# A change to a kernel

A Trainium2 kernel in raw Bass. Each change is traced through the code before it is run; then its result is given, and at the end why.

## The inputs

From the reference program:

~~~python
kernel_name = 'mk_decoder_postln_d1_seqx_r4_9bbc1a'
~~~

The reference program's inputs, by name, type and shape:

~~~text
x: float32 [8, 256, 512]
ctx_512: float32 [8, 256, 128]
L0_attn_Wq: float32 [512, 512]
L0_attn_Wk: float32 [512, 128]
L0_attn_Wv: float32 [512, 128]
L0_attn_Wo: float32 [512, 512]
L0_xattn_Wq: float32 [512, 512]
L0_xattn_Wkv_expand: float32 [1024, 128]
L0_xattn_Wout: float32 [512, 512]
L0_ffn_amp_w: float32 [512, 512]
L0_ffn_amp_b: float32 [512]
L0_ffn_ph_w: float32 [512, 512]
L0_ffn_ph_b: float32 [512]
L0_ffn_ent_w: float32 [2, 512, 2048]
L0_ffn_ent_b: float32 [2, 2048]
L0_ffn_ent_pw: float32 [2, 2048, 512]
L0_ffn_ent_pb: float32 [2, 512]
L0_ffn_path_w: float32 [2, 2, 512, 512]
L0_ffn_path_b: float32 [2, 2, 512]
L0_ffn_phase: float32 [2, 2, 512]
L0_ffn_ln3_g: float32 [2, 512]
L0_ffn_ln3_b: float32 [2, 512]
L0_ffn_ln4_g: float32 [2, 512]
L0_ffn_ln4_b: float32 [2, 512]
~~~

## The kernel

This version passes the check below. Parts that the changes do not touch are left out, as marked.

~~~python
from contextlib import ExitStack
import concourse.bass as bass
from concourse import mybir
F32 = mybir.dt.float32
F32R = mybir.dt.float32r
BF16 = mybir.dt.bfloat16
ALU = mybir.AluOpType
ACT = mybir.ActivationFunctionType
AX = mybir.AxisListType
P = 128
B, S, D = 8, 256, 512
L = 128
NH, HD = 16, 32
NKV = 4
KT = D // P
TT = S // P
# ... lines 17 to 22 left out
NB = B * S // (BT * P)
# ... lines 24 to 30 left out
KV = NKV * HD
# ... lines 32 to 41 left out
class Plan:
# ... lines 43 to 49 left out
    def after(self, it=0):
# ... lines 51 to 65 left out
        bank, k = self.at[name]
# ... lines 67 to 86 left out
def wait_alone(eng, sem, value, s_passed):
    eng.wait_ge(sem, value)
    eng.sem_inc(s_passed, 1)
# ... lines 90 to 95 left out
def build(nc, A):
    with ExitStack() as whole:
        def sem(name):
            return whole.enter_context(nc.semaphore(name))
        def sb(ctx, name, shape, dt=F32):
            return ctx.enter_context(nc.sbuf_tensor(name, shape, dt))
        banks = [whole.enter_context(nc.psum_tensor(f"bank{i}", [P, 512], F32)) for i in range(8)]
# ... lines 103 to 107 left out
        s_const, s_passed = sem("s_const"), sem("s_passed")
        with ExitStack() as ctx:
            attention_phase(nc, ctx, sb, sem, A, banks, zone, zone_raw, xb0, ident, s_const, s_passed)
        with ExitStack() as ctx:
            ffn_phase(nc, ctx, sb, sem, A, banks, zone, xb0, ident, s_passed)
class Turn:
    def __init__(self, before, own, after, base, r=None, stride=0):
        self.before, self.own, self.after = before, own, after
        self.base, self.r, self.stride = base, r, stride
        self.par = base % 2
        self.unit, self.units = 0, 0
    def lin(self, per, off=0):
        const = per * self.base + off
        return const if self.r is None else self.r * (per * self.stride) + const
    def groups(self, first, per=1, off=0):
        return self.lin(per * NG, per * (first + 1) + off)
    def steps(self):
        return NG if self.own else 2
    def copied_by_scalar(self):
        return (0,) if self.own == "self" else (0, 1)
    def scored(self, i):
        return self.own is not None
    def turned(self, i):
        return i > 0 if self.before is None else (self.own is not None or i == 0)
    def closed(self, i):
        return i > 1 if self.before is None else (self.own is not None or i < 2)
    def group_kind(self, i):
        return self.own if i >= 0 else self.before
    def fillers(self, i):
        own, after = self.own, self.after
# ... lines 138 to 170 stand in the diff
        n = self.unit
        for j, slot in enumerate(out):
            told = []
            for name in slot:
                if name != U:
                    told.append(name)
                    continue
                told.append(("fu", n))
                row = {1: n // 4 * 2 + 3, 3: n // 4 * 2 + 4}.get(n % 4, NL * ET)
                if row < NL * ET:
                    told.append(("sp", row))
                n += 1
            out[j] = told
        self.units = n - self.unit
        return out[i]
    def products(self):
        return [item for i in range(self.steps()) for item in self.fillers(i) if item[0] not in NO_PRODUCT]
NO_PRODUCT = ("sp", "gs")
PROLOGUE = [("sk", 0), ("sq", 0), ("sq", 1)]
SPLIT = ("sk", "sq", "ck", "cq", "x1t")
STACKED = ("sk", "sq", "ck", "cq")
P_BANKS = (3, 4)
T_BANKS, O_BANK = (5, 6), 7
class Products:
    def __init__(self, full, drained, s_hi):
        self.full, self.drained, self.s_hi = full, drained, s_hi
# ... lines 197 to 220 left out
    def tile(self, t, name, banks):
        return banks[P_BANKS[self.bank(t, name)]]
# ... lines 223 to 238 left out
def attention_phase(nc, ctx, sb, sem, A, banks, zone, zone_raw, acc, ident, s_const, s_passed):
# ... lines 240 to 244 left out
    xT_raw = raw[:, 1, :, :].rearrange("p z (k s) -> p (z k) s", s=S)
# ... lines 246 to 249 left out
    xT = sb(ctx, "xT", [P, 2, 2, KT, S], F32R)
    ctx_raw = sb(ctx, "ctx_raw", [P, S])
    ctxT = sb(ctx, "ctxT", [P, 2, S], F32R)
    stage = sb(ctx, "stage", [P, HG, 2, S], F32R)
    kstage = sb(ctx, "kstage", [P, 2, 2 * S], F32R)
    K3 = 3 * HD
    q3 = sb(ctx, "q3", [P, NG, HG, S], F32R)
    k3 = sb(ctx, "k3", [P, NG // 2, HG, 2, S], F32R)
    sv = sb(ctx, "sv", [P, 2, TT, KV])
    bias_sums = [bias_sum[:, :], sv[:, :, :, :].rearrange("p b t k -> p (b t k)")]
    cv = sb(ctx, "cv", [P, TT, D])
    PW = S // 2 + S
    UNITS = "ABC"
# ... lines 263 to 268 left out
    rT = sb(ctx, "rT", [P, 2, S])
    o32 = sb(ctx, "o32", [P, 2, S])
    oT = sb(ctx, "oT", [P, 2, 2, NG, S], F32R)
# ... lines 272 to 277 left out
    mask = sb(ctx, "mask", [P, S])
# ... lines 279 to 285 left out
    s_pb, s_pbm, s_pbst = sem("s_pb"), sem("s_pbm"), sem("s_pbst")
# ... lines 287 to 296 left out
    s_O, s_rT, s_o = sem("s_O"), sem("s_rT"), sem("s_o")
# ... lines 298 to 300 left out
    pr = Products([sem("s1_full0"), sem("s1_full1")], [sem("s1_drained0"), sem("s1_drained1")], sem("s1_hi"))
# ... lines 302 to 314 left out
    for ts in ([first], selfs, [last_self], [first_cross], *([t] for t in crosses), [last_cross], [flush]):
        for t in ts:
            if len(ts) == 2:
                t.r, t.rounds, t.stride = 0, ROUNDS, 2
            t.unit = unit_at
            t.fillers(0)
            unit_at += t.units
            for i in range(t.steps()):
                unit_turn.update({name[1]: t for name in t.fillers(i) if name[0] == "fu"})
        pr.turn(ts)
    assert unit_at == 2 * ET * NL
    def every_turn(eng, body):
        body(first)
        with eng.Fori(0, ROUNDS) as r:
            for t in selfs:
                t.r = r
                body(t)
        body(last_self)
        body(first_cross)
        for t in crosses:
            body(t)
        body(last_cross)
        body(flush)
    U = len(UNITS)
    raw_at, w_raw = 0, {}
    tiles = zone[:, :].rearrange("p (k h z d) -> p k h z d", k=4, h=2, z=2)
    gates = zone[:, :].rearrange("p (h c) -> p h c", h=2)
    for n, width in (("w_k", KT * KV), ("w_q", KT * D), ("w_v", KT * KV), ("w_o", KT * D)):
        w_raw[n] = zone_raw[:, raw_at:raw_at + width]
        raw_at += width
# ... lines 345 to 355 stand in the diff
                   for c in range(0, w_raw[n].shape[1], D)]
    CROSS_PIECES = [("w_ckv", 0, OFF_CKV)] + [("w_cq", c, OFF_CQ + c * D) for c in range(KT)] + [("w_ckv", 1, OFF_CKV + D)] + \
                   [("w_cout", c, OFF_COUT + c * D) for c in range(KT)]
    KEYS, QUERIES, VALUES, OUTPUTS = 1, 1 + KT, 2 + KT, 2 + 2 * KT
    C_KEYS, C_QUERIES, C_VALUES, C_OUTPUTS = OUTPUTS + 1, OUTPUTS + 1 + KT, OUTPUTS + 2 + KT, OUTPUTS + 2 + 2 * KT
    def split_at(t, i, early):
# ... lines 362 to 369 stand in the diff
    with nc.Block() as block:
        @block.sync
        def _(q):
            xT_of = A["xT"].rearrange("(k p) (b s) -> b p k s", p=P, b=B)
            ctx_of = A["ctxT"].rearrange("p (b s) -> b p s", b=B)
            x_of, x1_of, x2_of = (A[n].rearrange("b (t p) d -> b p t d", p=P) for n in ("x", "x1", "x2"))
            def load_weights(n):
                k = w_raw[n].shape[1] // A[n].shape[1]
                q.dma_start(w_raw[n].rearrange("p (k n) -> p k n", k=k), A[n].rearrange("(k p) n -> p k n", p=P)).then_inc(s_wraw[n], 16)
            def load_piece(n):
                name, k, _ = CROSS_PIECES[n]
                if n >= PARKED + 2:
                    wait_alone(q, s_wlo, OUTPUTS + n - 2 + 1, s_passed)
                src = A[name][:, k * D:(k + 1) * D] if name == "w_ckv" else A[name][k * P:(k + 1) * P, :]
                home, s_home, _ = piece_home(n)
                q.dma_start(home, src).then_inc(s_home, 16)
            def load_row(row):
                if row >= RR:
                    wait_alone(q, s_flo, row - RR + 1, s_passed)
                    wait_alone(q, s_fb, row - RR + 1, s_passed)
                l, kt = divmod(row, ET)
                for z, n in enumerate(("ent_wT", "ent_pw")):
                    q.dma_start(raw[:, row % RR, z, :], A[n][l, kt * P:(kt + 1) * P, :]).then_inc(s_fraw[row % RR], 16)
            def load_gate(g):
                if g < GR:
                    wait_alone(q, s_flo, NL * ET, s_passed)
# ... lines 396 to 423 left out
            def store(t):
                wait_alone(q, s_norm, t.lin(TT), s_passed)
                to = x1_of[t.lin(1, -1)] if t.before == "self" else x2_of[t.lin(1, -1 - B)]
                q.dma_start(to, xres[:, :, :]).then_inc(s_xo, 16)
                wait_alone(q, s_xo, t.lin(16), s_passed)
            def stack_q(t, name, n):
# ... lines 430 to 432 left out
                if n.base > 0:
                    wait_alone(q, s_S, n.lin(U * NG, U * (i + 1 - NG)), s_passed)
                for row, part in enumerate((0, 1, 0)):
                    q.dma_start(q3[row:K3:3, i, :, :].bitcast(F32), stage[:, i, part, :].bitcast(F32)).then_inc(s_qst[i], 16)
            def stack_k(t, name, n):
                kind, i = name
                pr.wait_drained(q, t, name)
                q.sem_inc(s_passed, 1)
                if kind == "sk" and n.base > 1:
                    wait_alone(q, s_S, n.lin(U * NG, -U * NG), s_passed)
                if kind == "ck":
                    wait_alone(q, s_S, n.lin(U * NG, U * (2 * i + 2 - NG)), s_passed)
                for row, part in enumerate((0, 0, 1)):
                    rows = slice(row, K3, 3)
                    if kind == "sk":
                        q.dma_start(k3[rows, n.par, :, 1, :].bitcast(F32), kstage[:, part, 0:S].bitcast(F32)).then_inc(s_kst, 16)
                    else:
                        q.dma_start(k3[rows, i, :, :, :].rearrange("p j g s -> p j (g s)").bitcast(F32), kstage[:, part, :].bitcast(F32)).then_inc(s_kst, 16)
            def next_turn(t):
                return Turn(None, None, None, t.base + 1, t.r, t.stride)
            def stack(t, name):
                n = t if name[0] in ("sq", "cq") and name[1] >= 2 else next_turn(t)
                if name[0] in ("sk", "ck"):
                    stack_k(t, name, n)
                elif name[0] in ("sq", "cq"):
                    stack_q(t, name, n)
            for name in PROLOGUE:
                stack(pro, name)
            def body(t):
                if t is first:
# ... lines 463 to 469 stand in the diff
                        pr.wait_full(q, last_self, ("x1t", TT - 1))
                        q.sem_inc(s_passed, 1)
                    else:
                        wait_alone(q, s_wlo, C_OUTPUTS, s_passed)
                    q.dma_start(x1b[:, :, :], x1_of[t.lin(1, 1 - B)]).then_inc(s_x1, 16)
                if t.own == "cross" and t.after == "cross":
                    wait_alone(q, s_cs, t.lin(1, 1 - B), s_passed)
                    q.dma_start(ctx_raw[:, :], ctx_of[t.lin(1, 1 - B)]).then_inc(s_ctx, 16)
                def between(i):
                    if i == 0 and t.after == "self" and t is not first:
                        wait_alone(q, s_xs, t.lin(1, 1), s_passed)
                        q.dma_start(xT_raw, xT_of[t.lin(1, 1)]).then_inc(s_xT, 16)
                    if i == 0 and t.before:
                        src = x_of[t.lin(1, -1)] if t.before == "self" else x1_of[t.lin(1, -1 - B)]
                        q.dma_start(xres[:, :, :], src).then_inc(s_x, 16)
                    if i == 0 and t is first:
                        load_weights("w_o")
                        q.dma_start(ctx_raw[:, :], ctx_of[0]).then_inc(s_ctx, 16)
                        q.dma_start(eb[:, :].rearrange("p (l k) -> p l k", l=NL), A["ent_b"].rearrange("l p k -> p l k")).then_inc(s_eb, 16)
                        wait_alone(q, s_mod, MOD_LINKS, s_passed)
                        q.dma_start(A["mod"].rearrange("(n p) -> n p", p=P), wave16).then_inc(s_modst, 16)
                    if i == 1 and t is first:
                        wait_alone(q, s_modst, 16, s_passed)
# ... lines 493 to 511 stand in the diff
                    if t is first_cross and i in (1, 2):
                        if i == 1:
                            pr.wait_full(q, t, ("x1t", TT - 1))
                            q.sem_inc(s_passed, 1)
                        load_piece(PARKED + 2 * i - 2)
                        load_piece(PARKED + 2 * i - 1)
                    if t in crosses[:-1] and i == 2:
                        pr.wait_full(q, t, ("x1t", TT - 1))
                        q.sem_inc(s_passed, 1)
                        q.dma_start(x1b[:, :, :], x1_of[t.lin(1, 2 - B)]).then_inc(s_x1, 16)
                    if t is last_cross and i == 0:
                        for g in range(GR):
                            load_gate(g)
                    if t is last_cross and i == 1:
                        for m in range(KT):
                            wait_alone(q, s_fd[m], 16 * NL, s_passed)
                        q.dma_start(acc[:, :, :], A["x2"].rearrange("(n b) (t p) d -> n p (b t) d", p=P, b=BT // TT)[0]).then_inc(s_xb0, 16)
                for i in range(t.steps()):
                    for name in t.fillers(i):
                        if name[0] == "sp":
                            if name[1] == 0:
                                store_path(t)
                                wait_alone(q, s_pst, 16 * B, s_passed)
                            if name[1] + RR - 1 < NL * ET:
                                load_row(name[1] + RR - 1)
                        elif name[0] == "gs":
# ... lines 538 to 547 left out
                if t.before:
# ... lines 549 to 551 left out
        def _(g):
# ... lines 553 to 558 left out
            g.affine_select(out=mask[:, P:S], in_=mask[:, P:S], compare_op=ALU.is_ge, fill=MASKED, base=0,
# ... lines 560 to 571 left out
            def body(t):
                def copies(i):
                    n = t.groups(i)
# ... lines 575 to 577 left out
                def split_output(i):
                    n = t.groups(i)
                    wait_alone(g, s_o, n, s_passed)
                    par = t.par if i >= 0 else 1 - t.par
                    split(oT[:, par, 0, i % NG, :], oT[:, par, 1, i % NG, :], o32[:, i % 2, :], s_oh, s_os, n)
                def split_x():
                    wait_alone(g, s_xT, t.lin(16, 32), s_passed)
                    split(xT[:, 1 - t.par, 0, :, :], xT[:, 1 - t.par, 1, :, :], xT_raw, s_xh, s_xs, t.lin(1, 1), parts=KT)
                def split_ctx():
                    if t.own == "cross":
                        pr.wait_full(g, t, ("cv", TT - 1))
# ... lines 589 to 613 left out
                    if t is first:
                        g.wait_ge(s_modb, 16)
                    for w in range(NP):
                        for c in halves:
                            ins = g.tensor_tensor(pair[:, w, c], pair[:, w, c], modb[:, NP * t.par + w, c], ALU.mult)
                    ins.then_inc(s_pm, 1)
                    wait_alone(g, s_pm, t.lin(1, 1), s_passed)
                    for c in halves:
                        ins = g.tensor_tensor(pair[:, 0, c], pair[:, 0, c], pair[:, 1, c], ALU.add)
                    ins.then_inc(s_pc, 1)
                def path_bias(l):
                    g.wait_ge(s_pb, 16)
                    for n in range(NP * l, NP * (l + 1)):
                        for c in halves:
                            ins = g.tensor_tensor(acc[:, n, c], acc[:, n, c], modb[:, n, c], ALU.mult)
                    ins.then_inc(s_pbm, 1)
                    g.wait_ge(s_pbm, 2 * l + 1)
                    for c in halves:
                        ins = g.tensor_tensor(acc[:, NP * l, c], acc[:, NP * l, c], acc[:, NP * l + 1, c], ALU.add)
                    ins.then_inc(s_pbm, 1)
                for i in range(t.steps()):
                    if t.turned(i):
                        copies(i - 1)
                    if t.closed(i):
                        split_output(i - 2)
                    if t.own == "self" and i == (2 if t is last_self else 3):
# ... lines 640 to 645 stand in the diff
                        elif name[0] == "sp":
# ... lines 647 to 654 stand in the diff
        @block.scalar
        def _(s):
            def weights(first, last):
                for n in range(first, last):
                    if n < OUTPUTS:
                        name, off, src = SELF_PIECES[n]
                        s.wait_ge(s_wraw[name], 16)
                    else:
                        m = n - OUTPUTS
                        off, (src, s_home, value) = CROSS_PIECES[m][2], piece_home(m)
                        s.wait_ge(s_home, value)
                    s.activation(W[:, 0, off:off + D], src, ACT.Copy).then_inc(s_whi, 1)
            def hi(t, name, out, scale=1.0):
                pr.wait_full(s, t, name)
                src = pr.tile(t, name, banks)[:, 0:512 if len(out.shape) == 3 else out.shape[1]]
                if len(out.shape) == 3:
                    src = src.rearrange("p (k s) -> p k s", k=KT)
                s.activation(out, src, ACT.Copy, scale=scale).then_inc(pr.s_hi, 1)
            def values(t, name, out):
                pr.wait_full(s, t, name)
                pr.drain(t, name, s.activation(out, pr.tile(t, name, banks)[:, 0:out.shape[1]], ACT.Copy))
            def projection(t, name):
                kind, i = name
                if kind in ("sq", "cq"):
                    uses = t.lin(LOADS, LOADS if i < 2 else 0)
                    if t.base > 0 or (i < 2 and t.base == 0):
                        s.wait_ge(s_qst[i], uses)
                    hi(t, name, stage[:, i, 0, :], SCALE)
                elif kind == "sk":
                    if t.base >= 0:
                        s.wait_ge(s_kst, t.lin(LOADS, LOADS))
                    hi(t, name, kstage[:, 0, 0:S])
                elif kind == "ck":
                    s.wait_ge(s_kst, t.lin(2 * LOADS, LOADS * (B + i) - 2 * LOADS * (B - 1)))
                    hi(t, name, kstage[:, 0, :])
                elif kind == "x1t":
                    hi(t, name, xT[:, 1 - t.par, 0, :, i * P:(i + 1) * P])
                elif kind == "sv":
                    values(t, name, sv[:, t.par, i, :])
                elif kind == "cv":
                    values(t, name, cv[:, i, :])
                elif kind == "sp":
                    row_hi(i)
                elif kind == "gs":
# ... lines 699 to 701 left out
                    s.activation(gates[:, 0, i * D:(i + 1) * D], gate_raw[:, i % GR, :], ACT.Copy).then_inc(s_ghi, 1)
            def row_hi(row):
                if row == 0:
                    s.wait_ge(s_wlo, OUTPUTS)
                if row == 2:
                    s.wait_ge(s_wlo, OUTPUTS + PARKED)
# ... lines 708 to 712 left out
                s.activation(tiles[:, row % 4, 0, :, :], raw[:, row % RR, :, :], ACT.Copy).then_inc(s_fhi, 1)
# ... lines 714 to 716 left out
            s.activation(xT[:, 0, 0, :, :], xT_raw, ACT.Copy).then_inc(s_x0, 1)
            weights(0, QUERIES)
            for name in PROLOGUE:
                projection(pro, name)
            weights(QUERIES, VALUES)
            def body(t):
                def step(i):
                    def exponentials(u):
                        if t.turned(i):
                            s.wait_ge(s_T, t.groups(i - 2, U, u + 1))
                        s.wait_ge(s_max, t.groups(i - 1, U, u + 1))
                        heads = range(HG) if u == 0 else range(2 * (u - 1), 2 * u)
                        width, qt = (P, 0) if u == 0 else (S, 1)
                        for c, j in enumerate(heads):
                            ins = s.activation(prob[:, u, c * width:(c + 1) * width], banks[u][:, c * width:(c + 1) * width], ACT.Exp,
                                               scale=-1.0, bias=nmax[:, i % 2, qt, j:j + 1], accum_out=den[:, i % 2, qt, j:j + 1])
                        ins.then_inc(s_exp, 1)
                    def copy(u):
                        s.wait_ge(s_T, t.groups(i - 2, U, u + 1))
                        bank = banks[T_BANKS[(U * (i - 1) + u) % 2]]
                        if u == 0:
                            if t.closed(i):
                                s.wait_ge(s_O, t.groups(i - 2))
                            out, src = probT[:, :, 0:P], bank[:, :].rearrange("p (j q) -> p j q", j=HG)
                        else:
                            out, src = probT[:, 2 * (u - 1):2 * u, P:PW], bank[:, :].rearrange("p (j q) -> p j q", j=2)
                        s.activation(out, src, ACT.Copy).then_inc(s_cp[u], 1)
                    for u in range(U):
                        if u in t.copied_by_scalar() and t.turned(i):
# ... lines 746 to 751 stand in the diff
                    for name in t.fillers(i):
                        projection(t, name)
                    if t is first_cross and i == 2:
                        pr.wait_full(s, t, ("wo", TT - 1))
                    weights(*split_at(t, i, False))
            every_turn(s, body)
        @block.vector
        def _(v):
            def weights(first, last):
                for n in range(first, last):
                    if n < OUTPUTS:
                        _, off, src = SELF_PIECES[n]
                    else:
                        off, src = CROSS_PIECES[n - OUTPUTS][2], piece_home(n - OUTPUTS)[0]
                    v.wait_ge(s_whi, n + 1)
                    v.tensor_tensor(W[:, 1, off:off + D], src, W[:, 0, off:off + D].bitcast(F32), ALU.subtract).then_inc(s_wlo, 1)
            def lo(t, name, hi, out, scale=1.0):
                pr.wait_hi(v, t, name)
                src = pr.tile(t, name, banks)[:, 0:512 if len(out.shape) == 3 else out.shape[1]]
                if len(out.shape) == 3:
                    src = src.rearrange("p (k s) -> p k s", k=KT)
                pr.drain(t, name, v.scalar_tensor_tensor(out, src, scale, hi.bitcast(F32), ALU.mult, ALU.subtract))
            def projection(t, name):
                kind, i = name
                if kind in ("sq", "cq"):
                    lo(t, name, stage[:, i, 0, :], stage[:, i, 1, :], SCALE)
                elif kind == "sk":
                    lo(t, name, kstage[:, 0, 0:S], kstage[:, 1, 0:S])
                elif kind == "ck":
                    lo(t, name, kstage[:, 0, :], kstage[:, 1, :])
                elif kind == "x1t":
                    x1T = xT[:, 1 - t.par, :, :, i * P:(i + 1) * P]
                    lo(t, name, x1T[:, 0, :, :], x1T[:, 1, :, :])
                elif kind == "sp":
# ... lines 786 to 800 left out
            def add_unit(t, name):
# ... lines 802 to 804 left out
                if chunk == 0:
# ... lines 806 to 809 left out
                    ins = v.tensor_copy(acc[:, m, :], pr.tile(t, name, banks)[:, :])
                else:
                    pr.wait_drained(v, unit_turn[n - KT], ("fu", n - KT))
                    ins = v.tensor_tensor(acc[:, m, :], pr.tile(t, name, banks)[:, :], acc[:, m, :], ALU.add)
# ... lines 814 to 826 left out
                link(v.scalar_tensor_tensor(wave16, turns16, -c, wave16, ALU.mult, ALU.add))
            link(v.tensor_scalar(wave16, wave16, PI / 4, 3.1415925, ALU.add, ALU.min))
            link(v.tensor_scalar(wave16, wave16, -3.1415925, None, ALU.max))
            v.wait_ge(s_sin, 1)
            link(v.tensor_scalar(wave16, wave16, 2 ** 0.5, None, ALU.mult))
            v.wait_ge(s_x0, 1)
            v.tensor_tensor(xT[:, 0, 1, :, :], xT_raw, xT[:, 0, 0, :, :].bitcast(F32), ALU.subtract).then_inc(s_xs, 1)
            weights(0, QUERIES)
            for name in PROLOGUE:
                projection(pro, name)
            weights(QUERIES, VALUES)
            def body(t):
                def maxima(i, u):
                    wait_alone(v, s_S, t.groups(i - 1, U, u + 1), s_passed)
                    width, qt = (P, 0) if u == 0 else (S, 1)
                    for c, j in enumerate(range(HG) if u == 0 else range(2 * (u - 1), 2 * u)):
                        scored = banks[u][:, c * width:(c + 1) * width]
                        ins = v.tensor_tensor_reduce(scored, scored, mask[:, S - width:S], scale=-1.0, scalar=3e38, op0=ALU.add, op1=ALU.min,
                                                     accum_out=nmax[:, i % 2, qt, j:j + 1])
                    ins.then_inc(s_max, 1)
                def probT_tile(i, u):
                    v.wait_ge(s_T, t.groups(i - 1, U, u + 1))
                    bank = banks[T_BANKS[(U * i + u) % 2]]
                    v.tensor_copy(probT[:, 2 * (u - 1):2 * u, P:PW], bank[:, :].rearrange("p (j q) -> p j q", j=2)).then_inc(s_cp[u], 1)
                def reciprocals(i):
                    v.wait_ge(s_exp, t.groups(i, U))
# ... lines 853 to 861 stand in the diff
                    v.tensor_tensor(o32[:, i % 2, :], bank[:, 0:S], rT[:, i % 2, :], ALU.mult).then_inc(s_o, 1)
                def step(i):
                    for u in range(U):
                        if t.scored(i):
# ... lines 866 to 872 stand in the diff
                def add_and_measure(name):
                    kind, i = name
                    n = t.lin(TT, i + 1 - TT)
                    pr.wait_full(v, t, name)
                    v.wait_ge(s_x, t.lin(16))
                    ins = v.tensor_tensor(xres[:, i, :], pr.tile(t, name, banks)[:, :], xres[:, i, :], ALU.add)
                    pr.drain(t, name, ins)
                    pr.wait_drained(v, t, name)
                    v.bn_stats(stats[:, i, :], xres[:, i, :]).then_inc(s_bn, 1)
                    wait_alone(v, s_bn, n, s_passed)
                    v.bn_aggr(mv[:, i, :], stats[:, i, :]).then_inc(s_agg, 1)
                    return n, i
# ... lines 885 to 894 stand in the diff
                                normalise(*ready)
# ... lines 896 to 902 stand in the diff
            v.wait_ge(s_norm, B * 2 * TT)
        @block.tensor
        def _(t_):
            def feature_major(t, name, w, src, kts, at=0):
                pr.wait_free(t_, t, name)
                pr.filled(t, name, split_products(t_, pr.tile(t, name, banks)[:, 0:S], w, src, kts))
            def token_major(t, name, src, w, kts, width):
                pr.wait_free(t_, t, name)
                pr.filled(t, name, split_products(t_, pr.tile(t, name, banks)[:, 0:width], src, w, kts))
            def weight(off, h, row, first_, n):
                return W[:, h, off + row * D + first_:off + row * D + first_ + n]
            def project_out(t, name, off):
                kind, i = name
                par = 1 - t.par
                pr.wait_free(t_, t, name)
                if i == 0:
                    t_.wait_ge(s_os, t.lin(NG))
                pr.filled(t, name, split_products(t_, pr.tile(t, name, banks)[:, :], lambda h, c: oT[:, par, h, c, i * P:(i + 1) * P],
                                                  lambda h, c: weight(off, h, c, 0, D), range(KT)))
            def fused(t, name):
                n = name[1]
                chunk, m = n // KT, n % KT
                row, cols = 2 * chunk, slice(m * P, (m + 1) * P)
                starts = chunk % (ET // 2) == 0
                pr.wait_free(t_, t, name)
                t_.wait_ge(s_flo, row + 2)
                bank = pr.tile(t, name, banks)
# ... lines 930 to 934 left out
            def projection(t, name):
                kind, i = name
                tok, own, nxt = slice(i * P, (i + 1) * P), t.par, 1 - t.par
                if kind == "sk":
                    t_.wait_ge(s_xs, t.lin(1, 2))
                    feature_major(t, name, lambda h, c: W[:, h, OFF_K + c * KV:OFF_K + (c + 1) * KV], lambda h, c: xT[:, nxt, h, c, :], range(KT))
                elif kind == "sv":
                    token_major(t, name, lambda h, c: xT[:, own, h, c, tok], lambda h, c: W[:, h, OFF_V + c * KV:OFF_V + (c + 1) * KV], range(KT), KV)
                elif kind in ("sq", "cq"):
                    par, off = nxt if i < 2 else own, OFF_Q if kind == "sq" else OFF_CQ
                    if kind == "cq" and i == 0:
                        for u in range(TT):
                            pr.wait_drained(t_, t, ("x1t", u))
                    feature_major(t, name, lambda h, c: weight(off, h, c, i * P, P), lambda h, c: xT[:, par, h, c, :], range(KT))
                elif kind == "ck":
# ... lines 950 to 952 left out
                    for g in (0, 1):
                        ins = split_products(t_, pr.tile(t, name, banks)[:, g * S:(g + 1) * S], lambda h, c: weight(OFF_CKV, h, 0, (2 * i + g) * P, P),
                                             lambda h, c: ctxT[:, h, :], [0], first=g == 0)
                    pr.filled(t, name, ins)
                elif kind == "cv":
# ... lines 958 to 960 left out
                elif kind == "wo":
                    project_out(t, name, OFF_WO)
                elif kind == "wout":
                    project_out(t, name, OFF_COUT)
                elif kind == "x1t":
# ... lines 966 to 968 left out
                    for c in range(KT):
                        ins = t_.transpose(pr.tile(t, name, banks)[:, c * P:(c + 1) * P], x1b[:, i, c * P:(c + 1) * P], ident[:, :])
                    pr.filled(t, name, ins)
            t_.wait_ge(s_xs, 1)
            for name in PROLOGUE:
                t_.wait_ge(s_wlo, KEYS if name[0] == "sk" else QUERIES)
                projection(pro, name)
            t_.wait_ge(s_wlo, VALUES)
            t_.wait_ge(s_const, 5)
            def body(t):
# ... lines 979 to 989 left out
                def scores(i, u, kh, qh):
                    bank = banks[u]
                    if t.turned(i):
                        t_.wait_ge(s_exp, t.groups(i - 2, U, u + 1))
                    width, at = (P, 0) if u == 0 else (S, P)
# ... lines 995 to 998 left out
                def transposes(i, u):
                    t_.wait_ge(s_exp, t.groups(i - 1, U, u + 1))
                    if u == 2:
                        t_.wait_ge(s_cp[0], t.groups(i))
                    elif t.before or i > 0:
                        t_.wait_ge(s_cp[u + 1], t.groups(i - 1))
                    bank = banks[T_BANKS[(U * i + u) % 2]]
# ... lines 1006 to 1008 left out
                def outputs(i):
                    n = t.groups(i)
                    bank = banks[O_BANK]
# ... lines 1012 to 1014 left out
                    for u in range(U):
                        t_.wait_ge(s_cp[u], n)
                    if t.before or i > 0:
                        t_.wait_ge(s_o, t.groups(i - 1))
                    if i == 0:
                        for u in range(TT):
                            pr.wait_drained(t_, t, ("sv" if own == "self" else "cv", u))
                    for kt in range(2):
                        for j in range(HG):
                            v_ = cv[:, kt, HD * (HG * g + j):HD * (HG * g + j + 1)] if own == "cross" else sv[:, par, kt, HD * j:HD * (j + 1)]
                            t_.matmul(bank[HD * j:HD * (j + 1), kt * P:S], v_, probT[:, j, kt * S:S + kt * P],
                                      start=kt == 0, stop=kt == 1, skip_group_check=True)
                    t_.wait_ge(s_wide, n)
                    for qt in range(TT):
                        ins = t_.transpose(bank[:, S + qt * P:S + (qt + 1) * P], rwide[:, i % 2, qt, :], ident[:, :])
                    ins.then_inc(s_O, 1)
                for i in range(t.steps()):
                    if t.scored(i):
                        kh, qh = stacked(i)
                    for u in range(U):
# ... lines 1035 to 1038 left out
                        if u == 0 and t.closed(i):
                            outputs(i - 2)
                    for name in t.fillers(i):
                        if t is last_self and name in (("ck", 0), ("cq", 0)):
                            t_.wait_ge(s_wlo, C_KEYS if name[0] == "ck" else C_QUERIES)
                        if t is first_cross and name == ("cv", 0):
                            t_.wait_ge(s_wlo, C_VALUES)
                        if name in (("wo", 0), ("wout", 0)):
                            t_.wait_ge(s_wlo, OUTPUTS if name[0] == "wo" else C_OUTPUTS)
# ... lines 1048 to 1065 left out
def ffn_phase(nc, ctx, sb, sem, A, banks, zone, xb0, ident, s_passed):
# ... lines 1067 to 1096 left out
    s_id, s_whi, s_wlo = sem("s3_id"), sem("s3_whi"), sem("s3_wlo")
# ... lines 1098 to 1125 left out
    for b in range(NB):
        plans.append(ring(plans[-1].after(), ffn_order(b == NB - 1)))
# ... lines 1128 to 1136 left out
    with nc.Block() as block:
# ... lines 1138 to 1218 left out
        def _(s):
            s.preload_act_table_set("silu_and_others")
            s.wait_ge(s_c, 4)
            def stage_hi(n):
# ... lines 1223 to 1225 left out
                for c in range(KT):
                    at = (n * KT + c) * D
                    s.activation(W[:, 0, at:at + D], stage_raw[n][:, c, :], ACT.Copy).then_inc(s_whi, 1)
            def x2T_hi(k, i):
                k.wait_full(("xt", i))
                bank = banks[k.plan.bank(("xt", i))][:, :].rearrange("p (k s) -> p k s", k=KT)
                s.activation(xT[:, 0, :, i * P:(i + 1) * P], bank, ACT.Copy).then_inc(s_hi, 1)
            def gates(k, block):
# ... lines 1234 to 1236 left out
                for m in range(KT):
# ... lines 1238 to 1241 left out
                    k.drain(("ph", m), s.activation(wave[:, m % 2, :], banks[k.plan.bank(("ph", m))][:, :], ACT.Tanh, bias=cols[:, KT + m:KT + m + 1]))
# ... lines 1243 to 1247 left out
                    k.drain(("amp", m), s.activation(amp[:, m % 2, :], banks[k.plan.bank(("amp", m))][:, :], ACT.Tanh, bias=half_ampb[:, m:m + 1], scale=0.5))
                    s.wait_ge(s_h0, n)
                    s.activation(hT[:, 0, m, :], wave[:, m % 2, :], ACT.Copy, scale=SQRT_HALF).then_inc(s_h0hi, 1)
# ... lines 1251 to 1258 left out
            s.wait_ge(s_wlo, 2 * NL * KT)
            def body(b, plan, last):
                k = Banks(s, plan, 0)
                def hT_of(u):
# ... lines 1263 to 1265 left out
                    bank = banks[plan.bank(("tr", u))]
# ... lines 1267 to 1272 left out
                    s.activation(hT[:, 0, :, i * P:(i + 1) * P], ht[:, u % HT, :, :], ACT.Copy).then_inc(s_hhi, 1)
# ... lines 1274 to 1282 left out
        def _(v):
            def x2T_lo(k, i, n):
                v.wait_ge(s_hi, n)
                bank = banks[k.plan.bank(("xt", i))][:, :].rearrange("p (k s) -> p k s", k=KT)
# ... lines 1287 to 1294 left out
            def stage_lo(n):
                for c in range(KT):
                    at = (n * KT + c) * D
                    v.wait_ge(s_whi, n * KT + c + 1)
                    v.tensor_tensor(W[:, 1, at:at + D], stage_raw[n][:, c, :], W[:, 0, at:at + D].bitcast(F32), ALU.subtract).then_inc(s_wlo, 1)
# ... lines 1300 to 1304 left out
            for m in range(KT):
# ... lines 1306 to 1308 left out
                if m == 1:
                    v.wait_ge(s_sums, 16 * (NL + 1))
                    for l in range(NL):
                        k.wait_full(("eb", l))
                        k.drain(("eb", l), v.tensor_tensor(bias[:, 2 * l, :], banks[plan_pro.bank(("eb", l))][:, :], ent_bias[:, l, :], ALU.add))
# ... lines 1314 to 1316 left out
            v.wait_ge(s_wlo, 2 * NL * KT)
            for l in range(NL):
                k.wait_drained(("eb", l))
            def body(b, plan, last):
# ... lines 1321 to 1326 left out
                def normalise(u, s_done):
                    i = u % BT
                    v.wait_ge(s_rstd, b * LN + number[u])
                    v.tensor_scalar(y[:, i, :], y[:, i, :], mv[:, i, 0:1], rstd[:, i, 1:2], ALU.subtract, ALU.mult).then_inc(s_done, 1)
                def unit(u):
# ... lines 1332 to 1335 left out
                    k.drain(("mm", u), v.tensor_tensor(y[:, i, :], banks[plan.bank(("mm", u))][:, :], bias[:, s_, :], ALU.add))
                    if u >= 1:
                        normalise(u - 1, s_norm)
# ... lines 1339 to 1356 left out
                normalise(UN, s_fin)
                normalise(UN - 1, s_norm)
                finish(2)
                normalise(UN + 1, s_fin)
# ... lines 1361 to 1363 left out
                normalise(UN + 2, s_fin)
                if not last:
                    h0(k, b + 1, 1)
                normalise(UN + 3, s_fin)
# ... lines 1368 to 1372 left out
        def _(t):
            def x2T(k, i, b):
                k.wait_free(("xt", i))
                for c in range(KT):
                    ins = t.transpose(banks[k.plan.bank(("xt", i))][:, c * P:(c + 1) * P], xb[b % 2][:, i, c * P:(c + 1) * P], ident[:, :])
                k.filled(("xt", i), ins)
            def gate(k, name, m):
                k.wait_free((name, m))
                k.filled((name, m), gate_products(t, banks[k.plan.bank((name, m))], gate_w, xT, name, m))
# ... lines 1382 to 1386 left out
            for m in range(KT):
                for name in ("ph", "amp"):
                    gate(k, name, m)
                if m == 1:
                    t.wait_ge(s_c, 4)
                    t.wait_ge(s_sums, 16 * (NL + 1))
                    for l in range(NL):
                        k.wait_free(("eb", l))
                        k.filled(("eb", l), t.matmul(banks[plan_pro.bank(("eb", l))][:, :], ones[:, :], sums[:, l, :], start=True, stop=True))
            def body(b, plan, last):
                k = Banks(t, plan, 0)
                def mm(u, cs):
                    s_, i = divmod(u, BT)
                    off = (OFF_ENT, OFF_PATH)[s_ % 2][s_ // 2]
                    if cs[0] == 0:
                        k.wait_free(("mm", u))
                        if b == 0:
                            t.wait_ge(s_wlo, KT * (s_ + 1))
                    ins = split_products(t, banks[plan.bank(("mm", u))][:, :], lambda h, c: hT[:, h, c, i * P:(i + 1) * P],
# ... lines 1406 to 1408 left out
                def transpose_norm(u):
                    t.wait_ge(s_norm, b * UN + (u + 1))
                    k.wait_free(("tr", u))
                    for c in range(KT):
                        ins = t.transpose(banks[plan.bank(("tr", u))][:, c * P:(c + 1) * P], y[:, u % BT, c * P:(c + 1) * P], ident[:, :])
# ... lines 1414 to 1436 left out
def layout(inputs):
# ... lines 1438 to 1444 left out
    wo = a["attn_Wo"].reshape(NKV, NH // NKV, HD, D).transpose(1, 0, 2, 3).reshape(D, D)
    col = lambda v: v.reshape(-1, P).T
    g3, b3, g4, b4 = (a[f"ffn_{n}"] for n in ("ln3_g", "ln3_b", "ln4_g", "ln4_b"))
    return {
        "x": x,
        "xT": c(x.reshape(B * S, D).T),
        "ctxT": c(a["ctx_512"].reshape(B * S, L).T),
# ... lines 1452 to 1454 left out
        "w_o": c(wo),
# ... lines 1456 to 1470 left out
def kernel(**inputs):
# ... lines 1472 to 1476 left out
    A["out"] = nc.dram_tensor("out", (B, S, D), F32, kind="ExternalOutput").ap()
    for n, shape in (("x1", (B, S, D)), ("x2", (B, S, D)), ("fd", (NL, 2, P, KT + 1, D)), ("mod", (NL * NP * D,))):
# ... lines 1479 to 1482 left out
~~~

## The check

Each version is built for the chip and then run in the instruction-level simulator with its race detector on. The run must end, and the outputs must be finite and agree with the reference within bounds. A version can fail by a data race, a semaphore race, a deadlock, NaN or inf, wrong values, a read of memory that it has not written, or a refusal by the build. The simulator fills memory that was never written with NaN and refuses most reads of bytes that still belong to an earlier tile. The race detector takes semaphore waits and drains, with what follows from them, as order. Queue order serves between TensorE's matmuls and transposes, except in the row-tile case below; on another engine it does not order a compute instruction's write after an earlier compute instruction's read, whatever the distance. It also counts as data races, when nothing orders them, two engines on one PSUM bank and 32-partition quadrant, reads included; two matmuls from different row tiles of one tiling mode into one bank and quadrant; and two Pool instructions in which different Q7 cores both read or both write the same 16 partitions, the cores being counted from each operand's start partition. A wait on an engine's compute instruction covers its earlier compute instructions. Most reads of SBUF or PSUM bytes last written under another tensor's name are refused, padding included.

## Change 1, to the kernel above

~~~diff
--- before.py
+++ after.py
@@ -138,33 +138,34 @@
         wo = {"self": "wo", "cross": "wout", None: None}[self.before]
         U, out = ("fu", None), [[], [], [], []]
         if own == "self":
-            out[0] += [("sv", 0), ("sq", 2)]
-            out[1] += [("sv", 1), ("sq", 3)]
+            out[0] += [("sv", 0), ("sq", 2), ("sv", 1)]
+            out[1] += [("sq", 3)]
+            if wo:
+                out[1] += [(wo, 0)]
             if after == "self":
+                out[2] += [("sk", 0), ("sq", 0)]
                 if wo:
-                    out[2] += [(wo, 0)]
                     out[3] += [(wo, 1)]
-                out[2] += [("sk", 0), ("sq", 0)]
                 out[3] += [("sq", 1)]
             else:
                 out[1] += [("x1t", 0), ("x1t", 1)]
-                out[2] += [("wo", 0), ("ck", 0), ("cq", 0), ("sp", 0), ("sp", 1)]
+                out[2] += [("ck", 0), ("cq", 0), ("sp", 0), ("sp", 1)]
                 out[3] += [("wo", 1), ("cq", 1), ("ck", 1), ("sp", 2)]
         elif own == "cross" and after:
             out[0] += [U, U, ("cq", 2), U]
             if wo == "wo":
-                out[1] += [U, ("cq", 3), U, ("cv", 0), ("cv", 1), ("x1t", 0), ("x1t", 1), U, ("wo", 0)]
-                out[2] += [U, ("ck", 0), U, ("cq", 0), ("wo", 1)]
+                out[1] += [U, ("cq", 3), U, ("wo", 0), ("cv", 0), ("cv", 1), ("x1t", 0), U, ("x1t", 1)]
+                out[2] += [U, ("wo", 1), ("ck", 0), U, ("cq", 0)]
                 out[3] += [U, U, ("cq", 1), ("ck", 1)]
             else:
                 out[1] += [U, ("cq", 3), U, ("cv", 0), ("cv", 1), ("x1t", 0), ("x1t", 1)]
                 out[2] += [U, ("wout", 0), ("ck", 0), U, ("cq", 0)]
                 out[3] += [U, ("wout", 1), U, ("cq", 1), ("ck", 1)]
         elif own == "cross":
-            out[0] += [("cq", 2)]
-            out[1] += [("cq", 3), ("cv", 0), ("cv", 1), ("gs", 0), ("gs", 1)]
-            out[2] += [("wout", 0), ("gs", 2), ("gs", 3)]
-            out[3] += [("wout", 1), ("gs", 4), ("gs", 5)]
+            out[0] += [("cq", 2), ("cq", 3), ("cv", 0), ("cv", 1)]
+            out[1] += [("wout", 0), ("gs", 0), ("gs", 1)]
+            out[2] += [("wout", 1), ("gs", 2), ("gs", 3)]
+            out[3] += [("gs", 4), ("gs", 5)]
         else:
             out[0] += [("gs", 6), ("gs", 7)]
             out[1] += [("wout", 0), ("wout", 1)]
@@ -345,11 +346,12 @@
     s_wraw = {n: sem(f"s_raw_{n}") for n in w_raw}
     PARKED = 2 + KT
     parked = zone_raw[:, 2 * 4 * D:2 * 4 * D + PARKED * D].rearrange("p (n d) -> p n d", n=PARKED)
+    PARKING = [2, 3, 0, 1, 4, 5]
     modb = zone_raw[:, 3 * 4 * D:4 * 4 * D].rearrange("p (n d) -> p n d", n=NL * NP)
     s_wring = [sem(f"s_wring{i}") for i in range(PARKED + 2)]
     def piece_home(n):
         if n < PARKED:
-            return parked[:, n, :], s_wring[n], 16
+            return parked[:, PARKING[n], :], s_wring[n], 16
         return x1b[:, n % 2, :], s_wring[PARKED + n % 2], 16 * ((n - PARKED) // 2 + 1)
     s_whi, s_wlo = sem("s_whi"), sem("s_wlo")
     SELF_PIECES = [(n, off + c, w_raw[n][:, c:c + D]) for n, off in (("w_k", OFF_K), ("w_q", OFF_Q), ("w_v", OFF_V), ("w_o", OFF_WO))
@@ -362,8 +364,7 @@
         if t is first and i >= 2 and not early:
             return VALUES + 2 * (i - 2), VALUES + 2 * (i - 1)
         if t is last_self:
-            return {(0, False): (OUTPUTS, C_KEYS), (1, False): (C_KEYS, C_KEYS + 2), (2, True): (C_KEYS + 2, C_QUERIES),
-                    (3, True): (C_QUERIES, C_VALUES)}.get((i, early), (0, 0))
+            return {(0, False): (OUTPUTS, C_KEYS), (1, False): (C_KEYS, C_QUERIES), (2, False): (C_QUERIES, C_VALUES)}.get((i, early), (0, 0))
         if t is first_cross and i >= 2 and not early:
             return C_VALUES + 2 * (i - 2), C_VALUES + 2 * (i - 1)
         return 0, 0
@@ -463,7 +464,9 @@
                     wait_alone(q, s_xs, 1, s_passed)
                     q.dma_start(xT_raw, xT_of[1]).then_inc(s_xT, 16)
                 if t is last_self:
-                    load_piece(0)
+                    wait_alone(q, s_wlo, OUTPUTS, s_passed)
+                    load_piece(2)
+                    load_piece(3)
                     q.dma_start(x1b[:, :, :], x1_of[0]).then_inc(s_x1, 16)
                 if t in (first_cross, crosses[0]):
                     if t is first_cross:
@@ -493,19 +496,20 @@
                         q.dma_start(modb, A["mod"].partition_broadcast(P).rearrange("p (n d) -> p n d", d=D)).then_inc(s_modb, 16)
                         q.dma_start(pair, A["path_w"][0][0]).then_inc(s_pw, 16)
                     if i == 2 and t is first:
+                        load_piece(0)
+                        load_piece(1)
                         q.dma_start(acc[:, :, :], A["path_b"].rearrange("l w d -> (l w d)").partition_broadcast(P).rearrange("p (n d) -> p n d", d=D)).then_inc(s_pb, 16)
                     if i == 1 and t.own == "self" and t.after == "self" and t is not first:
                         load_path(t)
                     if t is last_self and i == 0:
                         load_path(t)
-                        for n in range(1, 4):
-                            load_piece(n)
+                        wait_alone(q, s_pbm, 2, s_passed)
+                        load_piece(4)
+                        load_piece(5)
                     if t is last_self and i == 1:
                         for l in range(NL):
                             wait_alone(q, s_pbm, 2 * l + 2, s_passed)
                             q.dma_start(A["fd"][l, 1][:, KT, :], acc[:, NP * l, :]).then_inc(s_pbst, 16)
-                        for n in range(4, PARKED):
-                            load_piece(n)
                         wait_alone(q, s_xs, B, s_passed)
                         for row in range(RR - 1):
                             load_row(row)
@@ -640,6 +644,8 @@
                         path()
                     if t is last_self and i < NL:
                         path_bias(i)
+                    if i == 1 and t.after == "self":
+                        split_x()
                     for name in t.fillers(i):
                         if name[0] in ("wo", "wout"):
                             rstd_of(name)
@@ -647,8 +653,6 @@
                             row_lo(name[1])
                         elif name[0] == "gs":
                             gate_lo(name[1])
-                    if i == 1 and t.after == "self":
-                        split_x()
                     if i == 1 and t.after == "cross":
                         split_ctx()
             every_turn(g, body)
@@ -746,6 +750,12 @@
                             copy(u)
                         if t.scored(i):
                             exponentials(u)
+                        if u == 0 and t.closed(i):
+                            n = t.groups(i - 2)
+                            s.wait_ge(s_O, n)
+                            if t.before or i > 2:
+                                s.wait_ge(s_o, t.groups(i - 3))
+                            s.activation(rT[:, i % 2, :], banks[O_BANK][:, S:2 * S], ACT.Copy).then_inc(s_rT, 1)
                 for i in range(t.steps()):
                     step(i)
                     weights(*split_at(t, i, True))
@@ -853,9 +863,7 @@
                     v.reciprocal(rden[:, i % 2, :, :], den[:, i % 2, :, :]).then_inc(s_rden, 1)
                 def output(i):
                     n = t.groups(i)
-                    v.wait_ge(s_O, n)
                     bank = banks[O_BANK]
-                    v.tensor_copy(rT[:, i % 2, :], bank[:, S:2 * S]).then_inc(s_rT, 1)
                     v.wait_ge(s_rT, n)
                     if t.before or i >= 2:
                         v.wait_ge(s_os, t.groups(i - 2))
@@ -866,7 +874,7 @@
                             maxima(i, u)
                         if u == 0 and t.turned(i):
                             reciprocals(i - 1)
-                        if u == 0 and t.closed(i):
+                        if u == 1 and t.closed(i):
                             output(i - 2)
                         if u not in t.copied_by_scalar() and t.turned(i):
                             probT_tile(i - 1, u)
@@ -885,10 +893,13 @@
                 def normalise(n, i):
                     v.wait_ge(s_rstd, n)
                     v.tensor_scalar(xres[:, i, :], xres[:, i, :], mv[:, i, 0:1], rstd[:, i, 1:2], ALU.subtract, ALU.mult).then_inc(s_norm, 1)
+                ready = None
                 for i in range(t.steps()):
                     step(i)
+                    if ready:
+                        normalise(*ready)
+                        ready = None
                     weights(*split_at(t, i, True))
-                    ready = None
                     for name in t.fillers(i):
                         if name[0] in ("wo", "wout"):
                             if ready:
@@ -896,7 +907,7 @@
                             ready = add_and_measure(name)
                         elif name[0] != "gs":
                             projection(t, name)
-                    if ready:
+                    if ready and i == t.steps() - 1:
                         normalise(*ready)
                     weights(*split_at(t, i, False))
             every_turn(v, body)
~~~

### Trace

1. Hunks in order.
 - `fillers`: reorders products on P_BANKS (3, 4). Self turns: `sv 1` moves to step 0 and `wo 0` to step 1. First cross: `wo 0/1` move forward. Last cross: `cq 3`, `cv 0`, `cv 1` move to step 0, `wout 0/1` to steps 1 and 2.
 - `PARKING`: permutes the six parked slots in `zone_raw`; `s_wring` is unchanged.
 - `split_at`: last_self weights at steps 0, 1 and 2, all late.
 - Sync, three hunks: pieces 0 and 1 load in `first` step 2; 2 and 3 at the start of last_self after `s_wlo`; 4 and 5 after `s_pbm` 2.
 - Pool: `split_x` moves before the fillers.
 - Scalar: gains the `rT` copy out of bank 7. Vector: loses it, and `output` moves to u == 1.
 - Vector: `normalise` is deferred until after the next `step`.

2. Parked slots. With KT=4, D=512, KV=128 the raw weights occupy w_k 0..512, w_q 512..2560, w_v 2560..3072, w_o 3072..5120. `parked` starts at 4096: slots 0,1 are 4096..5120 (inside w_o), slots 2,3 are 5120..6144, slots 4,5 are 6144..7168 (modb rows 0,1).
 - Pieces 0,1 go to slots 2,3, outside w_o, so loading them in `first` while w_o is being split is sound as far as these views show.
 - Pieces 2,3 go to slots 0,1 and follow `wait_alone(q, s_wlo, OUTPUTS, s_passed)`, with OUTPUTS = 10, the last w_o piece.
 - Pieces 4,5 overwrite modb 0,1. `path_bias(0)` reads these, and its final increment makes `s_pbm` 2; the wait covers earlier Pool work too. `path` in last_self (base 7, par 1) reads modb 2,3. This closes.

3. Does the weight schedule still satisfy its readers? KEYS=1, QUERIES=5, VALUES=6, OUTPUTS=10, C_KEYS=11, C_QUERIES=15, C_VALUES=16. In last_self, step 0 gives 10..11, step 1 gives 11..15, step 2 gives 15..16. `ck 0` and `cq 0` in step 2 wait for 11 and 15, met by step 1. Row 2 in step 3 waits for OUTPUTS+PARKED = 16, met at the end of step 2. If the cross offsets reuse the self Q/K/V areas (the offsets are left out), the last own projections are `sv 1` in step 0 and `sq 3` in step 1. Scalar passes `pr.wait_full` for `sq 3` before the step 1 weights. This closes.

4. `rT` on Scalar. In step i, group i-2 is copied, and `rT[:, i % 2]` has the same parity as the slot Vector reads. Scalar waits for `s_O` n; Vector reads bank 7 columns 0..S only after `s_rT` n. Tensor refills bank 7 only after `s_o` of the preceding group. First trip, i=2 in `first`: no `s_o` wait and no earlier reader. At i=3: `s_o` >= 1. In flush step 1 the group is -1 and `closed(1)` holds. PSUM to SBUF through an ACTIVATE Copy is legal. No bank overlap remains.

5. Can that wait cycle? Tensor reaches `outputs(i-2)` in step i, needing `s_cp` and `s_wide` of group i-2, made in step i-1, and `s_o` of group i-3, also made by Vector in step i-1. Vector's `output` at u=1 stands behind `maxima(i, 1)`, whose scores need no `s_o` of group i-2. No cycle appears in the printed lines.

6. `wo 0` in step 1. `project_out` waits for `s_os` = `t.lin(NG)`, the whole previous turn. Its last group is closed at step 1 by `outputs(-1)` on Tensor, `output(-1)` on Vector and `split_output(-1)` on Pool, each before that engine's fillers. This closes. Moving `split_x` earlier on Pool keeps it behind `copies(0)` and `split_output(-1)`.

7. Deferred `normalise`. In a self turn `wo 0` is measured in step 1, normalised after `step(2)`; `wo 1` in step 3 is normalised at `i == t.steps() - 1`. The flush has both `wout` in step 1: the inner `if ready` handles the first and the end the second. `store` waits for `s_norm` at TT per turn. This closes.

8. Last cross, `cv` in step 0. Is the old content of `cv` finished with by then? `cv = sb(ctx, "cv", [P, TT, D])` has no parity index. Its reader is `outputs`: `v_ = cv[:, kt, HD * (HG * g + j):...] if own == "cross"`. Tensor runs `outputs(i - 2)` at u == 0 of step i. For last_cross, `closed` is true for every i:
 - step 0: `outputs(-2)`, group 2 of the preceding cross turn, then fillers `cq 2`, `cq 3`, `cv 0`, `cv 1`;
 - step 1: `outputs(-1)`, group 3 of the preceding cross turn, still reading that batch's `cv`, columns 384..511;
 - step 2: `outputs(0)`, first reader of the new `cv`.
 In the other cross turns `cv` stands in the fillers of step 1, behind `outputs(-1)` in Tensor order, so the full wait of the product covers that read. Now it does not.

9. Does anything hold Scalar's write back? `values(t, name, cv[:, i, :])` is `pr.wait_full(s, t, name)` followed by the activation. That full count comes from the step 0 matmuls, issued before `outputs(-1)`. The new `s_O` wait in Scalar's step 0 is for `t.groups(-2)`, one group too early; the wait for group -1 comes in Scalar's step 1, after the `cv` writes. A left-out wait on the `cv` product in Tensor could not cover matmuls Tensor issues later.

10. Could the write be ordered ahead of the read instead? `outputs(-1)` waits for `s_cp` of group -1, raised in step 0 before Scalar's fillers, for `s_wide` of group -1, and for `s_o` of group -2. The `pr.wait_drained` on `("cv", u)` is under `if i == 0` only, hence in step 2. `scores(1, 0)` and the transposes of group 0 depend on step 0 exponentials, also ahead of the `cv` writes. So neither order is enforced. Should the write land first, group 3 of the preceding batch would multiply by the last batch's values, so even an order that way would be wrong.

11. Remaining places: `wout 0/1` at steps 1 and 2 have their `s_os` count as in step 6, and `gs` items use no product bank. In the first cross turn `cv` still follows `outputs(-1)`.

12. Weighing: the parking, the weights, the `rT` move and the deferred normalise hold on the printed lines. The single-buffered `cv` is overwritten by Scalar in step 0 of the last cross turn while Tensor's step 1 matmuls of the previous turn's last group still have to read it, with no semaphore between. The forecast is a data race on SBUF `cv`, with wrong values as its secondary effect.

Verdict before the run: it fails with a data race (chance of passing: 4 in 100).

### Result

The version failed with a data race.

~~~text
RaceCondition: Single-core race (core 0)
WRITE(cv) without proper synchronization with prior op READ(cv) which is PE instruction #3799, but this WRITE is only synchronized with PE instructions through #3787.
Prior Instruction I-9463 :  PE Matmult wait:S[s_o]>=59 out=[dt.float32@bank7_set:[[512, 32], [1, 256]]] in=[dt.float32@probT_set:[[1536, 128], [1, 256]], dt.float32@cv_set+384:[[1024, 128], [1, 32]]] start_tensor_calc=True stop_tensor_calc=False tile_size=(128, 32) tile_position=(0, 0) 
Current Instruction I-3421 : ACT Activation wait:S[s1_full0]>=114 out=[dt.float32@cv_set:[[1024, 128], [1, 512]]] in=[dt.float32@bank3_set:[[512, 128], [1, 512]], 0, 1, 0] func=ActivationFunctionType.Copy  update:S[s1_drained0]++1
~~~

## Trying a fix

Steps 8 and 9 found it: in the message ACT's write of `cv` is ordered only through PE #3787, while PE #3799 reads `cv` at +384, group 3 of the previous batch, behind `s_o` >= 59, which is `outputs(-1)` of `last_cross`. The products must follow that call, as in the other cross turns.

~~~diff
--- before.py
+++ after.py
@@ -163,6 +163,6 @@
                 out[3] += [U, ("wout", 1), U, ("cq", 1), ("ck", 1)]
         elif own == "cross":
-            out[0] += [("cq", 2), ("cq", 3), ("cv", 0), ("cv", 1)]
-            out[1] += [("wout", 0), ("gs", 0), ("gs", 1)]
+            out[0] += [("cq", 2), ("cq", 3)]
+            out[1] += [("cv", 0), ("cv", 1), ("wout", 0), ("gs", 0), ("gs", 1)]
             out[2] += [("wout", 1), ("gs", 2), ("gs", 3)]
             out[3] += [("gs", 4), ("gs", 5)]
~~~

In step 1 Tensor issues `outputs(-1)` before either `cv` product, so Scalar's full wait covers the old reads. `outputs(0)` in step 2 still waits for both drains. The product plan is rebuilt from `fillers`, and `wout 0` keeps its place behind group -1. The early `cq 3` and `wout` products stay. The remaining risk is a second fault later in the last turn or in the flush, such as one around `gs`, that the first stop hid. Chance of passing: 87 in 100.

The patched version passed the check.

The pass confirms that the moved `cv` products close the race and that no second fault in `gs` or the flush was hidden; the patched version was not run on a chip. The patch cures the fault. It gives up one part of the change, the `cv` products in step 0 of the last cross turn, while `cq 3` and both `wout` stay early. The other hunks passed together with it, and no run tested one alone.

## Why change 1 failed

A wait on an engine's compute instruction covers that engine's earlier compute instructions: the check counts this as order, and the Trainium skill's TensorE page says that matmuls complete in program order. Before the change the `cv` products stood in step 1, behind `outputs(-1)`, so Scalar's full wait covered the last reads of the old values.

A chip would be exposed too: engines are ordered only by semaphores, so the write can land first and give the old batch the new values.

The trace in hindsight. The forecast was right, and steps 8 and 9 decided it.

Two slips. Step 1 says "Sync, three hunks"; the diff has two in the sync program. Step 10 has `s_cp` of group -1 "raised in step 0 before Scalar's fillers"; for a cross turn `copied_by_scalar` gives (0, 1), so `s_cp[2]` comes from Vector's `probT_tile`. The conclusion stands.

Step 3 rests on left-out weight offsets. The patched version keeps the parking, the `split_at` ranges, the Scalar `rT` copy and the deferred `normalise`, so its pass settles these in the simulator; the chip is not run.

To carry over. When a product that refills a single-buffered operand moves to an earlier step, check that the write is still ordered after the last read made for the previous turn, which this pipeline runs up to two steps late. Where the reader is the producing engine, as Tensor is here, a wait on the product gives that order only where the product follows that read in that engine's order; otherwise the write needs a wait that covers the read.
